# A change to a kernel

A Trainium2 kernel in Tile. Each change is traced through the code before it is run; then its result is given, and at the end why.

## The inputs

The reference program's inputs, by name, type and shape:

~~~text
x: float32 [4, 64, 128, 128]
L0_conv_in_proj_w: float32 [256, 64]
L0_conv_conv_w: float32 [128, 4]
L0_conv_conv_b: float32 [128]
L0_conv_x_proj_w: float32 [36, 128]
L0_conv_dt_proj_w: float32 [128, 4]
L0_conv_dt_proj_b: float32 [128]
L0_conv_A_log: float32 [128, 16]
L0_conv_D: float32 [128]
L0_conv_out_proj_w: float32 [64, 128]
L0_conv_proj_w: float32 [64, 64]
L0_conv_proj_b: float32 [64]
L0_conv_ln_g: float32 [64]
L0_conv_ln_b: float32 [64]
L1_conv_w1: float32 [8, 8, 8]
L1_conv_b1: float32 [8, 8]
L1_conv_w2: float32 [8, 8, 8]
L1_conv_b2: float32 [8, 8]
L2_conv_conv1_w: float32 [64, 64, 3, 3]
L2_conv_conv1_b: float32 [64]
L2_conv_bn1_g: float32 [64]
L2_conv_bn1_b: float32 [64]
L2_conv_bn1_m: float32 [64]
L2_conv_bn1_v: float32 [64]
L2_conv_conv2_w: float32 [64, 64, 3, 3]
L2_conv_conv2_b: float32 [64]
L2_conv_bn2_g: float32 [64]
L2_conv_bn2_b: float32 [64]
L2_conv_bn2_m: float32 [64]
L2_conv_bn2_v: float32 [64]
L2_conv_eca_w: float32 [1, 1, 3]
L3_conv_conv1_w: float32 [64, 64, 3, 3]
L3_conv_conv1_b: float32 [64]
L3_conv_conv2_w: float32 [64, 64, 3, 3]
L3_conv_conv2_b: float32 [64]
L3_conv_ln1_w: float32 [64]
L3_conv_ln1_b: float32 [64]
L3_conv_ln2_w: float32 [64]
L3_conv_ln2_b: float32 [64]
L3_conv_in_proj_w: float32 [256, 64]
L3_conv_conv1d_w: float32 [128, 1, 4]
L3_conv_conv1d_b: float32 [128]
L3_conv_x_proj_w: float32 [132, 128]
L3_conv_dt_proj_w: float32 [128, 4]
L3_conv_dt_proj_b: float32 [128]
L3_conv_A_log: float32 [128, 64]
L3_conv_D_param: float32 [128]
L3_conv_out_proj_w: float32 [64, 128]
L3_conv_fc1_w: float32 [256, 64]
L3_conv_fc1_b: float32 [256]
L3_conv_dw_w: float32 [256, 1, 3, 3]
L3_conv_dw_b: float32 [256]
L3_conv_fc2_w: float32 [64, 256]
L3_conv_fc2_b: float32 [64]
~~~

## The kernel

This version passes the check below.

~~~python
import math
from contextlib import ExitStack
import numpy as np
import concourse.bass as bass
import concourse.tile as tile
from concourse import mybir
from concourse._compat import with_exitstack
F32 = mybir.dt.float32
AF = mybir.ActivationFunctionType
ALU = mybir.AluOpType
AX = mybir.AxisListType
PSUM = bass.MemoryType.PSUM
DRAM = bass.MemoryType.DRAM
P = 128
B, C, HH, WW = 4, 64, 128, 128
HW = HH * WW
TC = 1024
NH = TC // 512
DI = 128
NUM, SIZE = 4, 32
NQ, DD = 4, 32
ND = DI // DD
SET6 = "natural_log_exp_and_others"
G = 16
NS_SIGN, NS_INV, N_SQUARE = 44, 36, 12
RTOL = 10.0 * 128 * 2.0 ** -23
LAMBD = 0.01
def _const_table():
    eye = np.eye(P)
    half = np.kron(np.eye(2), np.ones((C, C)))
    j2 = half / C
    c = np.arange(P)
    shift = [half * (c[:, None] - c[None, :] + 1 == k) for k in range(3)]
    p8, p16, p32 = np.arange(8), np.arange(16), np.arange(32)
    zak = np.kron(np.exp(-2j * np.pi * np.outer(p8, p8) / 8), np.eye(16))
    perm = np.kron(np.eye(8), np.eye(16)[(-p16) % 16])
    ang = 2 * np.pi * np.outer(p16, p16) / 16
    hart = np.kron(np.eye(8), np.cos(ang) + np.sin(ang))
    back = np.einsum(
        "pm,rn->prmn",
        np.exp(-2j * np.pi * np.outer(p8, p8) / 8) / np.sqrt(8.0),
        np.exp(-1j * ang),
    ).reshape(P, P) / (16.0 * np.sqrt(8.0))
    back = np.concatenate([back, back], axis=1)
    k32 = 2 * np.pi * np.outer(p32, p32) / 32
    cos, sin = np.tile(np.cos(k32), (4, 1)), np.tile(np.sin(k32), (4, 1))
    n, y = c[:, None] // SIZE, c[None, :] // SIZE
    dist = (SIZE * ((y - n) % NUM) + c[None, :] % SIZE - P / 2.0) ** 2
    side = np.arange(64, P + 1)[None, :]
    parts = {
        "eye": eye,
        "cent": eye - j2,
        "j2": j2,
        "sh0": shift[0],
        "sh1": shift[1],
        "sh2": shift[2],
        "zre": zak.real,
        "zim": zak.imag,
        "perm": perm,
        "hart": hart,
        "bre": back.real,
        "bim": -back.imag,
        "cos": cos,
        "nsin": -sin,
        "sin": sin,
        "cps": cos + sin,
        "smc": sin - cos,
        "cms": cos - sin,
        "dist": dist,
        "kcol": ((c - P / 2.0) ** 2)[:, None],
        "iarea": np.repeat(1.0 / (side * side), P, axis=0),
        "ones": np.ones((P, P)),
        "sel": np.tile(np.eye(DD), (NQ, 1)),
        "neye": -eye,
    }
    off, at = {}, 0
    for k, v in parts.items():
        off[k] = (at, at + v.shape[1])
        at += v.shape[1]
    return np.concatenate(list(parts.values()), axis=1).astype(np.float32), off
_CONST, _OFF = _const_table()
def _halves(ap, t0):
    return [ap[:, t0 + 512 * h : t0 + 512 * (h + 1)] for h in range(NH)]
class _Consts:
    def __init__(self, nc, pool, cst):
        w = _CONST.shape[1]
        self.t = pool.tile([P, w], F32, name="cst")
        nc.sync.dma_start(self.t, cst)
    def __getattr__(self, k):
        a, b = _OFF[k]
        return self.t[:, a:b]
def _dup(nc, pool, ap, name, eng=None):
    t = pool.tile([P, ap.shape[1]], F32, name=name)
    for h in range(2):
        (eng or nc.sync).dma_start(t[64 * h : 64 * (h + 1)], ap)
    return t
def _rstd(nc, out, in_, eps):
    nc.scalar.activation(out, in_, AF.Ln, bias=eps)
    nc.scalar.activation(out, out, AF.Exp, scale=-0.5)
class _Mamba:
    def __init__(self, ctx, tc, K, nst, w):
        nc = self.nc = tc.nc
        self.K, self.nst, self.ng = K, nst, nst // NQ
        cp = self.cp = ctx.enter_context(tc.tile_pool(name="mc", bufs=1))
        self.wp = ctx.enter_context(tc.tile_pool(name="mw", bufs=2))
        self.dram = ctx.enter_context(tc.tile_pool(name="md", bufs=2, space=DRAM))
        self.bp = ctx.enter_context(tc.tile_pool(name="mb", bufs=1, space=PSUM))
        self.misc = ctx.enter_context(tc.tile_pool(name="mm", bufs=2, space=PSUM))
        wx = _dup(nc, cp, w["in_wT"][:, :DI], "wx")
        self.taps = []
        for k in range(2):
            cw = cp.tile([P, DI], F32, name=f"cw{k}")
            for h in range(2):
                nc.sync.dma_start(
                    cw[64 * h : 64 * (h + 1)],
                    w["conv_wT"][2 * k + h : 2 * k + h + 1, :].to_broadcast([64, DI]),
                )
            tap = cp.tile([P, DI], F32, name=f"tap{k}")
            nc.vector.tensor_mul(tap, wx, cw)
            self.taps.append(tap)
        self.wz = cp.tile([P, DI], F32, name="wz")
        nc.vector.memset(self.wz, 0.0)
        nc.sync.dma_start(self.wz[64:], w["in_wT"][:, DI:])
        wbc = cp.tile([P, 2 * nst], F32, name="wbc")
        nc.sync.dma_start(wbc, w["xp_bcT"])
        self.spread = cp.tile([P, 2 * self.ng, NQ, DD], F32, name="spread")
        nc.vector.tensor_copy(
            self.spread.rearrange("p g q e -> p (g q) e"), wbc.unsqueeze(2).to_broadcast([P, 2 * nst, DD])
        )
        xpd = cp.tile([4, DI], F32, name="xpd")
        nc.sync.dma_start(xpd, w["xp_dt"])
        dtw = cp.tile([4, DI], F32, name="dtw")
        nc.sync.dma_start(dtw, w["dt_wT"])
        pm = self.pm()
        nc.tensor.matmul(pm[:, :DI], xpd, dtw, start=True, stop=True)
        self.wdt = cp.tile([P, DI], F32, name="wdt")
        nc.vector.tensor_copy(self.wdt, pm[:, :DI])
        cols = {}
        for k in ("conv_b", "dt_b", "D"):
            cols[k] = cp.tile([P, 1], F32, name=f"col_{k}")
            nc.sync.dma_start(cols[k], w[k])
        self.conv_b, self.dt_b = cols["conv_b"], cols["dt_b"]
        self.dD = cp.tile([P, P], F32, name="dD")
        nc.vector.tensor_scalar(self.dD, K.eye, cols["D"], None, ALU.mult)
        self.A = cp.tile([P, ND, self.ng], F32, name="A")
        with nc.allow_non_contiguous_dma(reason="the states on the partitions"):
            for q in range(NQ):
                for j in range(ND):
                    nc.sync.dma_start(
                        self.A[DD * q : DD * (q + 1), j, :],
                        w["A_log"][DD * j : DD * (j + 1), :].rearrange("e (g q) -> e g q", q=NQ)[:, :, q],
                    )
        nc.scalar.activation(self.A, self.A, AF.Exp)
        nc.vector.tensor_scalar_mul(self.A, self.A, -1.0)
        self.state = cp.tile([P, ND, self.ng], F32, name="state")
    def pm(self):
        return self.misc.tile([P, 512], F32, name="pm", tag="pm")
    def mm(self, pairs):
        pm = self.pm()
        for i, (l, r) in enumerate(pairs):
            self.nc.tensor.matmul(pm, l, r, start=i == 0, stop=i == len(pairs) - 1)
        return pm
    def t(self, name, bufs=None, w=TC):
        return self.wp.tile([P, w], F32, name=name, tag=name, bufs=bufs)
    def prepare(self, c, S, before_silu=None):
        nc, K = self.nc, self.K
        cols = [slice(512 * h, 512 * (h + 1)) for h in range(NH)]
        xc, sz = c["xc"], c["sz"] = self.t("xc"), self.t("sz")
        for h in range(NH):
            a = 512 * h
            pm = self.mm([(self.taps[0], S[:, a : a + 512]), (self.taps[1], S[:, a + 2 : a + 514])])
            nc.scalar.activation(xc[:, cols[h]], pm, AF.Identity, bias=self.conv_b)
            yield
        for h in range(NH):
            pm = self.mm([(self.wz, S[:, 512 * h + 2 : 512 * h + 514])])
            nc.scalar.copy(sz[:, cols[h]], pm)
            yield
        if before_silu:
            before_silu()
        nc.scalar.activation(xc, xc, AF.Silu)
        nc.scalar.activation(sz, sz, AF.Silu)
        nc.scalar.preload_act_table_set(SET6)
        yield
        pos, e, l, u = (self.t(k, 1) for k in ("pos", "e", "l", "u"))
        for h in range(NH):
            pm = self.mm([(self.wdt, xc[:, cols[h]])])
            nc.scalar.activation(e[:, cols[h]], pm, AF.Abs, bias=self.dt_b)
            nc.scalar.activation(pos[:, cols[h]], pm, AF.Relu, bias=self.dt_b)
            yield
        nc.scalar.activation(e, e, AF.Exp, scale=-1.0)
        nc.scalar.activation(l, e, AF.Ln, bias=1.0)
        nc.gpsimd.tensor_scalar(u, e, 1.0, 1.0, ALU.add, ALU.subtract)
        yield
        for h in range(NH):
            k = cols[h]
            pm = self.mm([(K.eye, e[:, k]), (K.neye, u[:, k]), (K.eye, l[:, k]), (K.eye, pos[:, k])])
            nc.scalar.copy(l[:, k], pm)
            yield
        d2 = self.dram.tile([2, DI, TC], F32, name="d2", tag="d2")
        nc.sync.dma_start(d2[0], l)
        nc.gpsimd.tensor_mul(u, l, xc)
        nc.sync.dma_start(d2[1], u)
        yield
        c["dl"], c["du"] = [], []
        for j in range(ND):
            for i, (k, bufs) in enumerate((("dl", 6), ("du", 6))):
                t = self.t(k, bufs)
                nc.sync.dma_start(
                    t, d2[i, DD * j : DD * (j + 1), :].unsqueeze(0).to_broadcast([NQ, DD, TC])
                )
                c[k].append(t)
        yield
    def _spread(self, k, xc, out):
        for h in range(NH):
            self.nc.tensor.matmul(
                out(h),
                self.spread[:, k].rearrange("p q e -> p (q e)"),
                xc[:, 512 * h : 512 * (h + 1)],
                start=True,
                stop=True,
            )
    def _C(self, c, g):
        cb = self.t("cb", 2)
        for h in range(NH):
            pm = self.mm([(self.spread[:, self.ng + g].rearrange("p q e -> p (q e)"), c["xc"][:, 512 * h : 512 * (h + 1)])])
            self.nc.scalar.copy(cb[:, 512 * h : 512 * (h + 1)], pm)
        return cb
    def _B(self, c, g):
        b = self.bp.tile([P, TC], F32, name="bb", tag="bb")
        self._spread(g, c["xc"], lambda h: b[:, 512 * h : 512 * (h + 1)])
        return b
    def _sums(self, c, g, hcs):
        nc, K = self.nc, self.K
        cols = [slice(512 * h, 512 * (h + 1)) for h in range(NH)]
        if g == 0:
            c["y"] = self.bp.tile([P, TC], F32, name="y", tag="y")
        for k in cols:
            if g == 0:
                for j in range(ND):
                    e = slice(DD * j, DD * (j + 1))
                    nc.tensor.matmul(c["y"][e, k], self.dD[:, e], c["xc"][:, k], start=True, stop=False)
            for j, hc in enumerate(hcs):
                nc.tensor.matmul(
                    c["y"][DD * j : DD * (j + 1), k], K.sel, hc[:, k], start=False, stop=g == self.ng - 1
                )
    def run(self, chunks, ahead, behind):
        nc = self.nc
        for c in chunks[:1]:
            for _ in ahead(c):
                pass
        owed = None
        for i, c in enumerate(chunks):
            if c.get("reset"):
                nc.gpsimd.memset(self.state, 0.0)
            def pieces():
                if i:
                    yield from behind(chunks[i - 1])
                if i + 1 < len(chunks):
                    yield from ahead(chunks[i + 1])
            side = pieces()
            b, cb = self._B(c, 0), self._C(c, 0)
            n = 0
            for g in range(self.ng):
                hcs = []
                nxt = None
                for j in range(ND):
                    da = self.t("da", 3)
                    nc.scalar.activation(da, c["dl"][j], AF.Exp, scale=self.A[:, j, g : g + 1])
                    bx = self.bp.tile([P, TC], F32, name="bx", tag="bx")
                    nc.vector.tensor_mul(bx, c["du"][j], b)
                    if j == ND - 1 and g + 1 < self.ng:
                        b = self._B(c, g + 1)
                    hs = self.t("hs", 7)
                    st = self.state[:, j, g : g + 1]
                    nc.vector.tensor_tensor_scan(hs, da, bx, st, ALU.mult, ALU.add)
                    nc.gpsimd.tensor_copy(st, hs[:, TC - 1 : TC])
                    nc.gpsimd.tensor_mul(hs, hs, cb)
                    hcs.append(hs)
                    if j == 0 and owed:
                        self._sums(*owed)
                    if j == 1 and g + 1 < self.ng:
                        nxt = self._C(c, g + 1)
                    n += 1
                    if n > 1:
                        for _ in range(self.per):
                            next(side, None)
                owed = c, g, hcs
                cb = nxt
            for _ in side:
                pass
        self._sums(*owed)
        for _ in behind(chunks[-1]):
            pass
    def gated(self, c):
        yg = self.t("yg", 1)
        self.nc.vector.tensor_mul(yg, c["y"], c["sz"])
        return yg
    def project(self, wT, y, plus=None):
        pm = self.pm()
        for h in range(NH):
            rows = slice(64 * h, 64 * (h + 1))
            if plus is not None:
                self.nc.tensor.matmul(pm[rows], self.K.eye[:, rows], plus, start=True, stop=False)
            self.nc.tensor.matmul(
                pm[rows], wT, y[:, 512 * h : 512 * (h + 1)], start=plus is None, stop=True
            )
        return pm
    def rstd(self, sq, eps):
        pv = self.mm([(self.K.j2, sq)])
        _rstd(self.nc, sq, pv, eps)
@with_exitstack
def layer0(ctx, tc, K, w, x, x1):
    nc = tc.nc
    m = _Mamba(ctx, tc, K, 16, w)
    m.per = 2
    cp, wp = m.cp, m.wp
    eps = cp.tile([P, 1], F32, name="eps")
    nc.vector.memset(eps, 1e-5)
    pw = cp.tile([64, 64], F32, name="pw")
    nc.sync.dma_start(pw, w["proj_w"])
    ow = cp.tile([64, DI], F32, name="ow")
    nc.sync.dma_start(ow, w["out_w"])
    pb = cp.tile([64, 1], F32, name="pb")
    nc.sync.dma_start(pb, w["proj_b"])
    pm = m.pm()
    nc.tensor.matmul(pm[:64, :64], pw, K.cent[:64, :64], start=True, stop=True)
    m1 = cp.tile([64, 64], F32, name="m1")
    nc.vector.tensor_copy(m1, pm[:64, :64])
    pm = m.pm()
    nc.tensor.matmul(pm[:, :64], ow, m1, start=True, stop=True)
    woT = cp.tile([P, 64], F32, name="woT")
    nc.vector.tensor_copy(woT, pm[:, :64])
    cent2 = cp.tile([64, P], F32, name="cent2")
    for h in range(2):
        nc.vector.tensor_copy(cent2[:, 64 * h : 64 * (h + 1)], K.cent[:64, :64])
    pm = m.pm()
    nc.tensor.matmul(pm[:, :1], cent2, pb, start=True, stop=True)
    ob = cp.tile([P, 1], F32, name="ob")
    nc.vector.tensor_copy(ob, pm[:, :1])
    lng = _dup(nc, cp, w["ln_g"], "lng")
    lnb = _dup(nc, cp, w["ln_b"], "lnb")
    finish = []
    def flush():
        while finish:
            finish.pop()()
    def ahead(c):
        b, t0 = c["at"]
        S = m.t("S", 2, TC + 2)
        for h, back in ((0, 3), (1, 2)):
            rows = S[64 * h : 64 * (h + 1)]
            lead = min(back, max(0, back - t0))
            if lead:
                if b:
                    nc.sync.dma_start(rows[:, :lead], x[b - 1, :, HW - lead :])
                else:
                    nc.gpsimd.memset(rows[:, :lead], 0.0)
            nc.sync.dma_start(rows[:, lead:], x[b, :, t0 - back + lead : t0 - back + TC + 2])
        c["res"] = m.t("res", 2, 512)
        for h, src in enumerate(_halves(x[b], t0)):
            nc.sync.dma_start(c["res"][64 * h : 64 * (h + 1)], src)
        yield from m.prepare(c, S, flush)
    def behind(c):
        yg = m.gated(c)
        yield
        pm = m.project(woT, yg)
        pc = m.t("pc", 2, 512)
        nc.scalar.activation(pc, pm, AF.Identity, bias=ob)
        o = m.t("o", 2, 512)
        nc.scalar.activation(o, pm, AF.Square, bias=ob)
        yield
        m.rstd(o, eps)
        yield
        nc.gpsimd.tensor_mul(o, pc, o)
        yield
        def last():
            nc.scalar.activation(o, o, AF.Silu, scale=lng, bias=lnb)
            nc.gpsimd.tensor_add(o, o, c["res"])
            b, t0 = c["at"]
            for h, dst in enumerate(_halves(x1[b], t0)):
                nc.sync.dma_start(dst, o[64 * h : 64 * (h + 1)])
        finish.append(last)
    chunks = [{"at": divmod(i * TC, HW), "reset": i == 0} for i in range(B * HW // TC)]
    m.run(chunks, ahead, behind)
    flush()
def _gradients(ctx, tc, K, x1, out):
    nc = tc.nc
    R = 32
    with tc.tile_pool(name="sob", bufs=2) as sp, tc.tile_pool(name="sobc", bufs=1) as sc, tc.tile_pool(
        name="sobp", bufs=1, space=PSUM
    ) as pp:
        best = sc.tile([P, B, HH // R], F32, name="best")
        for b in range(B):
            img = x1[b].rearrange("c (h r w) -> (c h) r w", h=2, w=C)
            for k in range(HH // R):
                r0 = k * R
                X = sp.tile([P, R + 2, C + 2], F32, name="X", tag="X")
                lo, hi = max(r0 - 1, 0), min(r0 + R + 1, HH)
                at = lo - (r0 - 1)
                nc.gpsimd.memset(X[:, :, 0:1], 0.0)
                nc.gpsimd.memset(X[:, :, C + 1 : C + 2], 0.0)
                if at:
                    nc.gpsimd.memset(X[:, 0:1, :], 0.0)
                if hi < r0 + R + 1:
                    nc.gpsimd.memset(X[:, R + 1 : R + 2, :], 0.0)
                nc.sync.dma_start(X[:, at : at + hi - lo, 1 : C + 1], img[:, lo:hi, :])
                up, mid, dn = X[:, 0:R, :], X[:, 1 : R + 1, :], X[:, 2 : R + 2, :]
                v = sp.tile([P, R, C + 2], F32, name="v", tag="v")
                nc.gpsimd.tensor_add(v, up, dn)
                nc.vector.scalar_tensor_tensor(v, mid, 2.0, v, ALU.mult, ALU.add)
                d = sp.tile([P, R, C + 2], F32, name="d", tag="d")
                nc.gpsimd.tensor_sub(d, dn, up)
                gx = sp.tile([P, R, C], F32, name="gx", tag="gx")
                nc.vector.tensor_sub(gx, v[:, :, 2:], v[:, :, :C])
                gy = sp.tile([P, R, C], F32, name="gy", tag="gy")
                nc.vector.tensor_add(gy, d[:, :, 2:], d[:, :, :C])
                nc.vector.scalar_tensor_tensor(gy, d[:, :, 1 : C + 1], 2.0, gy, ALU.mult, ALU.add)
                nc.scalar.activation(gx, gx, AF.Abs)
                nc.scalar.activation(gy, gy, AF.Abs)
                nc.gpsimd.tensor_add(gx, gx, gy)
                nc.vector.tensor_reduce(best[:, b, k : k + 1], gx, AX.XY, ALU.max)
        top = sc.tile([P, B], F32, name="top")
        nc.vector.tensor_reduce(top, best, AX.X, ALU.max)
        pt = pp.tile([B, P], F32, name="pt")
        nc.tensor.transpose(pt, top, K.eye)
        bmax = sc.tile([B, 1], F32, name="bmax")
        nc.vector.tensor_reduce(bmax, pt, AX.X, ALU.max)
        po = pp.tile([P, 1], F32, name="po")
        nc.tensor.matmul(po, K.ones[:B, :], bmax, start=True, stop=True)
        nc.vector.tensor_scalar_mul(out, po, 1.0 / B)
def _dual_window(tc, K, lm, nscale, r4):
    nc = tc.nc
    with ExitStack() as ctx:
        cp = ctx.enter_context(tc.tile_pool(name="dw", bufs=1))
        ip = ctx.enter_context(tc.tile_pool(name="dwi", bufs=2))
        pp = ctx.enter_context(tc.tile_pool(name="dwp", bufs=2, space=PSUM))
        ps1 = ctx.enter_context(tc.tile_pool(name="dws", bufs=2, space=PSUM))
        def col(name, n=1):
            return cp.tile([P, n], F32, name=name)
        def small(n):
            return ps1.tile([P, 8], F32, name="sm", tag="sm")[:, :n]
        win = col("win")
        nc.scalar.activation(win, K.kcol, AF.Exp, scale=nscale)
        pz = small(2)
        nc.tensor.matmul(pz[:, 0:1], K.zre, win, start=True, stop=True)
        nc.tensor.matmul(pz[:, 1:2], K.zim, win, start=True, stop=True)
        z = col("z", 2)
        nc.vector.tensor_copy(z, pz)
        z2 = col("z2", 2)
        nc.vector.tensor_mul(z2, z, z)
        d = col("d")
        nc.vector.tensor_add(d, z2[:, 0:1], z2[:, 1:2])
        nc.vector.tensor_scalar_max(d, d, 1e-30)
        nc.scalar.activation(d, d, AF.Sqrt)
        rd = col("rd")
        nc.vector.reciprocal(rd, d)
        ph = col("ph", 2)
        nc.vector.tensor_scalar(ph, z, rd, None, ALU.mult)
        nc.vector.tensor_scalar_mul(ph[:, 1:2], ph[:, 1:2], -1.0)
        pr = small(2)
        nc.tensor.matmul(pr, K.perm, ph, start=True, stop=True)
        ev, od = col("ev", 2), col("od", 2)
        nc.vector.tensor_add(ev, ph, pr)
        nc.vector.tensor_sub(od, ph, pr)
        c = col("c", 2)
        nc.vector.tensor_sub(c[:, 0:1], ev[:, 0:1], od[:, 1:2])
        nc.vector.tensor_add(c[:, 1:2], ev[:, 1:2], od[:, 0:1])
        nc.vector.tensor_scalar_mul(c, c, 0.5)
        km = cp.tile([P, P], F32, name="km")
        nc.vector.tensor_scalar(km, K.hart, d, None, ALU.mult)
        pk = pp.tile([P, 2, P], F32, name="pk", tag="pk")
        nc.tensor.transpose(pk[:, 0, :], km, K.eye)
        nc.vector.tensor_scalar(km, pk[:, 0, :], d, None, ALU.mult)
        k2 = cp.tile([P, P], F32, name="k2")
        pw = km
        for i in range(N_SQUARE):
            scr = ip.tile([P, P], F32, name="scr", tag="scr")
            s = ip.tile([P, 1], F32, name="s", tag="s")
            nc.scalar.activation(scr, pw, AF.Square, accum_out=s)
            pk = pp.tile([P, 2, P], F32, name="pk", tag="pk")
            nc.tensor.matmul(pk[:, 0, :], pw, pw, start=True, stop=True)
            pt = small(1)
            nc.tensor.matmul(pt, K.ones, s, start=True, stop=True)
            rs = ip.tile([P, 1], F32, name="rs", tag="rs")
            nc.vector.reciprocal(rs, pt)
            if i == 0:
                nc.vector.tensor_copy(k2, pk[:, 0, :])
            pw = ip.tile([P, P], F32, name="pw", tag="pw")
            nc.vector.tensor_scalar(pw, pk[:, 0, :], rs, None, ALU.mult)
        tr = col("tr", 2)
        for i, o in enumerate((k2, K.eye)):
            scr = ip.tile([P, P], F32, name="scr", tag="scr")
            nc.vector.tensor_mul(scr, pw, o)
            nc.vector.tensor_reduce(tr[:, i : i + 1], scr, AX.X, ALU.add)
        pt = small(2)
        nc.tensor.matmul(pt, K.ones, tr, start=True, stop=True)
        rn = col("rn")
        rt = col("rt")
        nc.vector.reciprocal(rt, pt[:, 1:2])
        nc.vector.tensor_mul(rn, rt, pt[:, 0:1])
        nc.scalar.activation(rn, rn, AF.Sqrt)
        nc.vector.tensor_scalar_mul(rn, rn, 1.001)
        nc.vector.reciprocal(rn, rn)
        nc.vector.tensor_scalar(km, km, rn, None, ALU.mult)
        tau = RTOL / 1.001
        i75 = cp.tile([P, 2, P], F32, name="i75")
        X = ip.tile([P, 2, P], F32, name="X", tag="X")
        for i, sg in enumerate((tau, -tau)):
            nc.vector.tensor_scalar_mul(i75[:, i, :], K.eye, 0.75)
            nc.vector.scalar_tensor_tensor(X[:, i, :], K.eye, sg, km, ALU.mult, ALU.add)
        for _ in range(NS_SIGN):
            py = pp.tile([P, 2, P], F32, name="pk", tag="pk")
            for i in range(2):
                nc.tensor.matmul(py[:, i, :], X[:, i, :], X[:, i, :], start=True, stop=True)
            Z = ip.tile([P, 2, P], F32, name="Z", tag="Z")
            nc.vector.scalar_tensor_tensor(Z, py, -0.25, i75, ALU.mult, ALU.add)
            px = pp.tile([P, 2, P], F32, name="pk", tag="pk")
            for i in range(2):
                nc.tensor.matmul(px[:, i, :], X[:, i, :], Z[:, i, :], start=True, stop=False)
                nc.tensor.matmul(px[:, i, :], Z[:, i, :], X[:, i, :], start=False, stop=True)
            X = ip.tile([P, 2, P], F32, name="X", tag="X")
            nc.vector.tensor_copy(X, px)
        pi, qi = cp.tile([P, P], F32, name="pi"), cp.tile([P, P], F32, name="qi")
        nc.vector.tensor_sub(qi, X[:, 0, :], X[:, 1, :])
        nc.vector.tensor_scalar_mul(qi, qi, 0.5)
        nc.vector.tensor_sub(pi, K.eye, qi)
        pk = pp.tile([P, 2, P], F32, name="pk", tag="pk")
        nc.tensor.matmul(pk[:, 0, :], km, pi, start=True, stop=False)
        nc.tensor.matmul(pk[:, 0, :], pi, km, start=False, stop=True)
        A = cp.tile([P, P], F32, name="A")
        nc.vector.scalar_tensor_tensor(A, pk[:, 0, :], 0.5, qi, ALU.mult, ALU.add)
        X = A
        for _ in range(NS_INV):
            py = pp.tile([P, 2, P], F32, name="pk", tag="pk")
            nc.tensor.matmul(py[:, 0, :], A, X, start=True, stop=True)
            Z = ip.tile([P, P], F32, name="Zi", tag="Zi")
            nc.vector.scalar_tensor_tensor(Z, py[:, 0, :], -0.5, K.eye, ALU.mult, ALU.add)
            px = pp.tile([P, 2, P], F32, name="pk", tag="pk")
            nc.tensor.matmul(px[:, 0, :], X, Z, start=True, stop=False)
            nc.tensor.matmul(px[:, 0, :], Z, X, start=False, stop=True)
            X = ip.tile([P, P], F32, name="Xi", tag="Xi")
            nc.vector.tensor_copy(X, px[:, 0, :])
        pu = small(2)
        nc.tensor.matmul(pu, pi, c, start=True, stop=True)
        nc.vector.tensor_copy(c, pu)
        pu = small(2)
        nc.tensor.matmul(pu, X, c, start=True, stop=True)
        fac = col("fac")
        nc.vector.tensor_scalar(fac, lm, -0.125, 0.5 * math.log(5.0) - 0.25 * math.log(2.0), ALU.mult, ALU.add)
        nc.scalar.activation(fac, fac, AF.Exp)
        nc.vector.tensor_mul(fac, fac, rn)
        nc.vector.tensor_mul(fac, fac, d)
        v = col("v", 2)
        nc.vector.tensor_scalar(v, pu, fac, None, ALU.mult)
        pr4 = small(NUM)
        for m in range(NUM):
            a = P - SIZE * m
            nc.tensor.matmul(pr4[:, m : m + 1], K.bre[:, a : a + P], v[:, 0:1], start=True, stop=False)
            nc.tensor.matmul(pr4[:, m : m + 1], K.bim[:, a : a + P], v[:, 1:2], start=False, stop=True)
        nc.vector.tensor_copy(r4, pr4)
@with_exitstack
def layer1(ctx, tc, K, w, x1, x2):
    nc = tc.nc
    cp = ctx.enter_context(tc.tile_pool(name="l1c", bufs=1))
    mg = cp.tile([P, 1], F32, name="mg")
    _gradients(ctx, tc, K, x1, mg)
    lm = cp.tile([P, 1], F32, name="lm")
    nc.scalar.activation(lm, mg, AF.Ln, scale=20.0 / (HH * WW))
    nscale = cp.tile([P, 1], F32, name="nscale")
    nc.scalar.activation(nscale, lm, AF.Exp, scale=0.5)
    nc.vector.tensor_scalar_mul(nscale, nscale, -math.pi / 25.0)
    amp = cp.tile([P, 1], F32, name="amp")
    nc.vector.tensor_scalar(amp, lm, 0.125, 0.25 * math.log(2.0) - 0.5 * math.log(5.0), ALU.mult, ALU.add)
    nc.scalar.activation(amp, amp, AF.Exp)
    r4 = cp.tile([P, NUM], F32, name="r4")
    _dual_window(tc, K, lm, nscale, r4)
    def outer(name, col_, tab):
        t = cp.tile([P, NUM, SIZE], F32, name=name)
        nc.vector.tensor_mul(
            t, tab.unsqueeze(1).to_broadcast([P, NUM, SIZE]), col_.unsqueeze(2).to_broadcast([P, NUM, SIZE])
        )
        return t
    fa = cp.tile([P, 2, NUM, SIZE], F32, name="fa")
    fb = cp.tile([P, 2, NUM, SIZE], F32, name="fb")
    rb = r4.unsqueeze(2).to_broadcast([P, NUM, SIZE])
    for t, i, tab in ((fa, 0, K.cos), (fa, 1, K.nsin), (fb, 0, K.cps), (fb, 1, K.smc)):
        nc.vector.tensor_mul(t[:, i], tab.unsqueeze(1).to_broadcast([P, NUM, SIZE]), rb)
    hm = cp.tile([P, NUM, SIZE], F32, name="hm")
    hmf = hm.rearrange("p y l -> p (y l)")
    nc.scalar.activation(hmf, K.dist, AF.Exp, scale=nscale)
    nc.vector.tensor_scalar(hmf, hmf, amp, None, ALU.mult)
    ga = cp.tile([P, 2, NUM, SIZE], F32, name="ga")
    lt = cp.tile([P, 2, SIZE, NUM, SIZE], F32, name="lt")
    for i, tab, rtab in ((0, K.cps, K.cos), (1, K.cms, K.sin)):
        nc.vector.tensor_mul(ga[:, i], hm, tab.unsqueeze(1).to_broadcast([P, NUM, SIZE]))
        for xx in range(NUM):
            nc.vector.tensor_mul(
                lt[:, i, :, xx, :],
                hm[:, xx, :].unsqueeze(2).to_broadcast([P, SIZE, SIZE]),
                rtab.unsqueeze(1).to_broadcast([P, SIZE, SIZE]),
            )
    NG = C // G
    w1 = cp.tile([P, NG, P], F32, name="w1")
    nc.sync.dma_start(w1, w["w1bd"].rearrange("g p q -> p g q"))
    w2 = cp.tile([P, NG, P], F32, name="w2")
    nc.sync.dma_start(w2, w["w2bd"].rearrange("g p q -> p g q"))
    b1 = cp.tile([P, NG], F32, name="b1")
    nc.sync.dma_start(b1, w["b1p"])
    b2 = cp.tile([P, NG, P], F32, name="b2")
    nc.sync.dma_start(b2.rearrange("p g q -> p (g q)"), w["b2r"].to_broadcast([P, NG * P]))
    xp = ctx.enter_context(tc.tile_pool(name="l1x", bufs=2))
    wp = ctx.enter_context(tc.tile_pool(name="l1w", bufs=1))
    pa = ctx.enter_context(tc.tile_pool(name="l1p", bufs=4, space=PSUM))
    MU = P // G
    for b in range(B):
        X = xp.tile([P, HH, C], F32, name="X1", tag="X1")
        nc.sync.dma_start(X, x1[b].rearrange("c (h r w) -> (c h) r w", h=2, w=C))
        for g in range(NG):
            ch = slice(g * G, (g + 1) * G)
            def ps():
                return pa.tile([P, 1024], F32, name="p1", tag="p1")
            Z = wp.tile([P, 2, P, G], F32, name="Z", tag="Z", bufs=2)
            for c0 in range(0, G, 4):
                p = ps().rearrange("p (c i m) -> p c i m", c=4, i=2)
                for c in range(4):
                    nc.tensor.matmul(
                        p[:, c], X[:, :, g * G + c0 + c], fa.rearrange("p i m k -> p (i m k)"), start=True, stop=True
                    )
                nc.vector.tensor_copy(Z[:, :, :, c0 : c0 + 4].rearrange("p i m c -> p c i m"), p)
            O = wp.tile([P, G, P], F32, name="O", tag="O")
            for k0 in range(0, G, 8):
                p = ps().rearrange("p (k n) -> p k n", k=8)
                for k in range(8):
                    rows = slice((k0 + k) * MU, (k0 + k + 1) * MU)
                    for i in range(2):
                        nc.tensor.matmul(
                            p[:, k],
                            Z[:, i, rows, :].rearrange("p m c -> p (m c)"),
                            fb[:, i].rearrange("p m k -> p (m k)"),
                            start=i == 0,
                            stop=i == 1,
                        )
                nc.scalar.copy(O[:, k0 : k0 + 8], p)
            O1 = wp.tile([P, G, P], F32, name="O1", tag="O1")
            for k0 in range(0, G, 8):
                p = ps().rearrange("p (k n) -> p k n", k=8)
                for k in range(0, 8, 4):
                    nc.tensor.matmul(p[:, k : k + 4], w1[:, g], O[:, k0 + k : k0 + k + 4], start=True, stop=True)
                nc.scalar.activation(O1[:, k0 : k0 + 8], p, AF.Relu, bias=b1[:, g : g + 1])
            xs = wp.tile([P, G, P], F32, name="xs", tag="xs")
            for k0 in range(0, G, 8):
                ks = slice(k0, k0 + 8)
                p = ps().rearrange("p (k n) -> p k n", k=8)
                for k in range(8):
                    nc.tensor.matmul(p[:, k], O1[:, k0 + k], w2[:, g], start=True, stop=True)
                nc.vector.tensor_add(xs[:, ks], p, b2[:, g].unsqueeze(1).to_broadcast([P, 8, P]))
                cl = wp.tile([P, 8, P], F32, name="cl", tag="cl")
                nc.vector.tensor_scalar(cl, xs[:, ks], -LAMBD, LAMBD, ALU.max, ALU.min)
                nc.gpsimd.tensor_sub(xs[:, ks], xs[:, ks], cl)
            V = wp.tile([P, 2, G, P], F32, name="V", tag="V", bufs=2)
            xr = xs.rearrange("p k (m c) -> p (k m) c", c=G)
            for c0 in range(0, G, 4):
                p = ps().rearrange("p (c i m) -> p c i m", c=4, i=2)
                for c in range(4):
                    nc.tensor.matmul(
                        p[:, c], xr[:, :, c0 + c], ga.rearrange("p i m k -> p (i m k)"), start=True, stop=True
                    )
                nc.scalar.copy(V[:, :, c0 : c0 + 4, :].rearrange("p i c m -> p c i m"), p)
            Vl = V.rearrange("p i c (y l) -> p i l y c", l=SIZE)
            Xl = X[:, :, ch].rearrange("p (y l) c -> p l y c", l=SIZE)
            for l0 in range(0, SIZE, 16):
                p = ps().rearrange("p (l y c) -> p l y c", l=16, y=NUM)
                for l in range(16):
                    for i in range(2):
                        nc.tensor.matmul(
                            p[:, l],
                            lt[:, i, l0 + l].rearrange("p x k -> p (x k)"),
                            Vl[:, i, l0 + l],
                            start=i == 0,
                            stop=i == 1,
                        )
                nc.vector.tensor_add(Xl[:, l0 : l0 + 16], Xl[:, l0 : l0 + 16], p)
        nc.sync.dma_start(x2[b].rearrange("c (h r w) -> (c h) r w", h=2, w=C), X)
def _blockdiag(w):
    o = np.zeros((C // G, P // G, G, P // G, G), w.dtype)
    for g in range(C // G):
        for m in range(P // G):
            for j in range(G // 8):
                o[g, m, 8 * j : 8 * j + 8, m, 8 * j : 8 * j + 8] = w[g * (G // 8) + j]
    return o.reshape(C // G, P, P)
def _layer1_weights(w1, b1, w2, b2):
    b1, b2 = b1.reshape(C // G, 1, G), b2.reshape(C // G, 1, G)
    rep = (C // G, P // G, G)
    return {
        "w1bd": _blockdiag(w1),
        "w2bd": _blockdiag(w2),
        "b1p": np.broadcast_to(b1, rep).reshape(C // G, P).T,
        "b2r": np.broadcast_to(b2, rep).reshape(1, -1),
    }
RW = WW + 2
def _conv(tc, pool, W, src, done):
    nc = tc.nc
    for r in range(0, HH, 4):
        p = pool.tile([P, 4, WW], F32, name="cv", tag="cv")
        for k in range(9):
            dy, dx = divmod(k, 3)
            nc.tensor.matmul(
                p, W[:, k, :], src[:, r + dy : r + dy + 4, dx : dx + WW], start=k == 0, stop=k == 8
            )
        done(r, p)
@with_exitstack
def layer2_convs3(ctx, tc, K, w, w3, x2, x3, t3):
    nc = tc.nc
    cp = ctx.enter_context(tc.tile_pool(name="l2c", bufs=1))
    wp = ctx.enter_context(tc.tile_pool(name="l2w", bufs=3))
    cv = ctx.enter_context(tc.tile_pool(name="l2p", bufs=6, space=PSUM))
    sm = ctx.enter_context(tc.tile_pool(name="l2s", bufs=1, space=PSUM))
    wts = []
    for src in (w["c1"], w["c2"], w3["c1"], w3["c2"]):
        t = cp.tile([P, 9, P], F32, name=f"cw{len(wts)}")
        nc.gpsimd.memset(t, 0.0)
        for h in range(2):
            nc.sync.dma_start(t[64 * h : 64 * (h + 1), :, 64 * h : 64 * (h + 1)], src)
        wts.append(t)
    eps = cp.tile([P, 1], F32, name="eps2")
    nc.vector.memset(eps, 1e-5)
    norms = []
    for i in "12":
        g, b, m, v, cb = (
            _dup(nc, cp, w[k], f"{k}_") for k in (f"bn{i}_g", f"bn{i}_b", f"bn{i}_m", f"bn{i}_v", f"c{i}_b")
        )
        _rstd(nc, v, v, eps)
        nc.vector.tensor_mul(g, g, v)
        nc.vector.tensor_sub(cb, cb, m)
        nc.vector.tensor_mul(cb, cb, g)
        nc.vector.tensor_add(cb, cb, b)
        norms.append((g, cb))
    bias3 = [_dup(nc, cp, w3[k], f"{k}3") for k in ("c1_b", "c2_b")]
    eca = cp.tile([P, 3], F32, name="eca")
    nc.sync.dma_start(eca, w["eca"].to_broadcast([P, 3]))
    band = cp.tile([P, P], F32, name="band")
    nc.vector.tensor_scalar(band, K.sh0, eca[:, 0:1], None, ALU.mult)
    nc.vector.scalar_tensor_tensor(band, K.sh1, eca[:, 1:2], band, ALU.mult, ALU.add)
    nc.vector.scalar_tensor_tensor(band, K.sh2, eca[:, 2:3], band, ALU.mult, ALU.add)
    bufs = []
    for i in range(2):
        t = cp.tile([P, HH + 2, RW], F32, name=f"img{i}")
        nc.gpsimd.memset(t[:, 0:1, :], 0.0)
        nc.gpsimd.memset(t[:, HH + 1 : HH + 2, :], 0.0)
        nc.gpsimd.memset(t[:, :, 0:1], 0.0)
        nc.gpsimd.memset(t[:, :, RW - 1 : RW], 0.0)
        bufs.append(t)
    a, bb = bufs
    ain, bin_ = (t[:, 1 : HH + 1, 1 : WW + 1] for t in bufs)
    def into(dst, func, scale, bias):
        def done(r, p):
            nc.scalar.activation(dst[:, r : r + 4, :], p, func, scale=scale, bias=bias)
        return done
    NSUM = HH // 2 + 1
    for pr in range(2):
        img2 = x2[2 * pr : 2 * pr + 2].rearrange("b c (r w) -> (b c) r w", w=WW)
        img3 = x3[2 * pr : 2 * pr + 2].rearrange("b c (r w) -> (b c) r w", w=WW)
        for r in range(0, HH, 32):
            nc.sync.dma_start(ain[:, r : r + 32, :], img2[:, r : r + 32, :])
        _conv(tc, cv, wts[0], a, into(bin_, AF.Relu, *norms[0]))
        _conv(tc, cv, wts[1], bb, into(ain, AF.Relu, *norms[1]))
        part = wp.tile([P, 2, NSUM], F32, name="part", tag="part")
        nc.vector.memset(part[:, 1, 0:1], 0.0)
        nc.vector.tensor_reduce(part[:, 0, 0:1], ain[:, HH // 2 :, WW // 2 :], AX.XY, ALU.add)
        for i in range(1, NSUM):
            j = HH // 2 - i
            nc.vector.tensor_reduce(part[:, 0, i : i + 1], ain[:, j, j:], AX.X, ALU.add)
            nc.vector.tensor_reduce(part[:, 1, i : i + 1], ain[:, j + 1 :, j], AX.X, ALU.add)
        add = wp.tile([P, NSUM], F32, name="add", tag="add")
        nc.vector.tensor_add(add, part[:, 0, :], part[:, 1, :])
        sq = wp.tile([P, NSUM], F32, name="sq", tag="sq")
        nc.vector.tensor_tensor_scan(sq, K.ones[:, :NSUM], add, 0.0, ALU.mult, ALU.add)
        nc.vector.tensor_mul(sq, sq, K.iarea)
        py = sm.tile([P, NSUM], F32, name="py", tag="py")
        nc.tensor.matmul(py, band, sq, start=True, stop=True)
        sg = wp.tile([P, NSUM], F32, name="sg", tag="sg")
        nc.scalar.activation(sg, py, AF.Sigmoid)
        nc.vector.tensor_mul(sg, sg, sq)
        gate = wp.tile([P, 1], F32, name="gate", tag="gate")
        nc.vector.tensor_reduce(gate, sg, AX.X, ALU.add)
        nc.vector.tensor_scalar_mul(gate, gate, 1.0 / NSUM)
        for r in range(0, HH, 8):
            rows = slice(r, r + 8)
            res = wp.tile([P, 8, WW], F32, name="res2", tag="res2")
            nc.sync.dma_start(res, img2[:, rows, :])
            nc.vector.scalar_tensor_tensor(res, ain[:, rows, :], gate, res, ALU.mult, ALU.add)
            nc.scalar.activation(ain[:, rows, :], res, AF.Relu)
            nc.sync.dma_start(img3[:, rows, :], ain[:, rows, :])
        _conv(tc, cv, wts[2], a, into(bin_, AF.Relu, 1.0, bias3[0]))
        tok = t3[2 * pr : 2 * pr + 2].rearrange("b c (r w) -> (b c) r w", w=WW)
        stage = {}
        def store(r, p):
            if r % 16 == 0:
                stage["t"] = wp.tile([P, 16, WW], F32, name="tok", tag="tok", bufs=2)
            nc.vector.tensor_scalar(stage["t"][:, r % 16 : r % 16 + 4, :], p, bias3[1], None, ALU.add)
            if r % 16 == 12:
                nc.sync.dma_start(tok[:, r - 12 : r + 4, :], stage["t"])
        _conv(tc, cv, wts[3], bb, store)
@with_exitstack
def layer3_mamba(ctx, tc, K, w, t3, x3, s3, n3):
    nc = tc.nc
    m = _Mamba(ctx, tc, K, 64, w)
    m.per = 1
    cp = m.cp
    eps = cp.tile([P, 1], F32, name="eps3")
    nc.vector.memset(eps, 1e-5)
    woT = cp.tile([P, 64], F32, name="woT")
    nc.sync.dma_start(woT, w["out_wT"])
    g1, b1, g2, b2 = (_dup(nc, cp, w[k], f"{k}_") for k in ("ln1_w", "ln1_b", "ln2_w", "ln2_b"))
    def centred(x, out):
        pm = m.mm([(K.cent, x)])
        nc.scalar.copy(out[0], pm)
        nc.scalar.activation(out[1], pm, AF.Square)
    last = {}
    def ahead(c):
        b, t0 = c["at"]
        X = m.t("X", 2)
        if t0:
            nc.sync.dma_start(X[:64], t3[b, :, t0 - 1 : t0 - 1 + TC])
        else:
            nc.gpsimd.memset(X[:64, 0:1], 0.0)
            nc.sync.dma_start(X[:64, 1:], t3[b, :, : TC - 1])
        nc.sync.dma_start(X[64:], t3[b, :, t0 : t0 + TC])
        c["tr"], c["xr"] = m.t("tr", 2, 512), m.t("xr", 2, 512)
        for h in range(NH):
            nc.sync.dma_start(c["tr"][64 * h : 64 * (h + 1)], _halves(t3[b], t0)[h])
            nc.sync.dma_start(c["xr"][64 * h : 64 * (h + 1)], _halves(x3[b], t0)[h])
        yield
        S = m.t("S", 2, TC + 2)
        if t0:
            nc.gpsimd.tensor_copy(S[:, :2], last["S"][:, TC : TC + 2])
        else:
            nc.gpsimd.memset(S[:, :2], 0.0)
        for h in range(NH):
            xs, sq = m.t("nxc", 2, 512), m.t("nsq", 2, 512)
            centred(X[:, 512 * h : 512 * (h + 1)], (xs, sq))
            yield
            m.rstd(sq, eps)
            yield
            cols = S[:, 2 + 512 * h : 514 + 512 * h]
            nc.gpsimd.tensor_mul(cols, xs, sq)
            nc.gpsimd.tensor_scalar(cols, cols, g1, b1, ALU.mult, ALU.add)
            yield
        if not t0:
            nc.gpsimd.memset(S[:64, 2:3], 0.0)
        last["S"] = S
        yield from m.prepare(c, S)
    def behind(c):
        yg = m.gated(c)
        yield
        tr = c["tr"]
        pm = m.project(woT, yg, tr)
        nc.scalar.copy(tr, pm)
        yield
        nc.gpsimd.tensor_add(c["xr"], c["xr"], tr)
        xs, o = m.t("nxc", 2, 512), m.t("o", 2, 512)
        centred(tr, (xs, o))
        yield
        m.rstd(o, eps)
        yield
        nc.gpsimd.tensor_mul(o, xs, o)
        nc.gpsimd.tensor_scalar(o, o, g2, b2, ALU.mult, ALU.add)
        b, t0 = c["at"]
        for h in range(NH):
            nc.sync.dma_start(_halves(s3[b], t0)[h], c["xr"][64 * h : 64 * (h + 1)])
            nc.sync.dma_start(_halves(n3[b], t0)[h], o[64 * h : 64 * (h + 1)])
        yield
    chunks = [{"at": (b, t0), "reset": t0 == 0} for b in range(B) for t0 in range(0, HW, TC)]
    m.run(chunks, ahead, behind)
@with_exitstack
def layer3_ffn(ctx, tc, K, w, n3, s3, out):
    nc = tc.nc
    R = 16
    HR = (R + 2) // 2
    cp = ctx.enter_context(tc.tile_pool(name="ffc", bufs=1))
    wp = ctx.enter_context(tc.tile_pool(name="ffw", bufs=2))
    hp = ctx.enter_context(tc.tile_pool(name="ffp", bufs=2, space=PSUM))
    dp = ctx.enter_context(tc.tile_pool(name="ffd", bufs=4, space=PSUM))
    op = ctx.enter_context(tc.tile_pool(name="ffo", bufs=2, space=PSUM))
    f1 = cp.tile([P, 2, 2, P], F32, name="f1")
    nc.vector.memset(f1, 0.0)
    for h in range(2):
        nc.sync.dma_start(f1[64 * h : 64 * (h + 1), h], w["fc1_wT"].rearrange("c (t q) -> c t q", t=2))
    f2 = cp.tile([P, 2, 64], F32, name="f2")
    nc.sync.dma_start(f2, w["fc2_wT"].rearrange("(t q) c -> q t c", t=2))
    cols = {}
    for k in ("fc1_b", "dw_b"):
        cols[k] = cp.tile([P, 2], F32, name=f"ff_{k}")
        nc.sync.dma_start(cols[k], w[k].rearrange("(t q) o -> q (t o)", t=2))
    dww = cp.tile([P, 2, 9], F32, name="dww")
    nc.sync.dma_start(dww, w["dw_w"].rearrange("(t q) k -> q t k", t=2))
    diag = cp.tile([P, 2, 9, P], F32, name="diag")
    for t in range(2):
        for k in range(9):
            nc.vector.tensor_scalar(diag[:, t, k, :], K.eye, dww[:, t, k : k + 1], None, ALU.mult)
    b2 = _dup(nc, cp, w["fc2_b"], "fc2b_")
    for b in range(B):
        nimg = n3[b].rearrange("c (r w) -> c r w", w=WW)
        simg = s3[b].rearrange("c (r w) -> c r w", w=WW)
        oimg = out[b].rearrange("c (r w) -> c r w", w=WW)
        for r0 in range(0, HH, R):
            N = wp.tile([P, HR, WW], F32, name="N", tag="N")
            rng = []
            if r0 == 0:
                nc.vector.memset(N[:64, 0:1, :], 0.0)
            if r0 + R == HH:
                nc.vector.memset(N[64:, HR - 1 : HR, :], 0.0)
            for h in range(2):
                lo, hi = r0 - 1 + h * HR, r0 - 1 + (h + 1) * HR
                a, e = max(lo, 0), min(hi, HH)
                rng.append((a - lo, e - lo))
                nc.sync.dma_start(N[64 * h : 64 * (h + 1), a - lo : e - lo, :], nimg[:, a:e, :])
            res = wp.tile([P, R // 2, WW], F32, name="res3", tag="res3")
            for q in range(R // 4):
                h, k = q % 2, q // 2
                nc.sync.dma_start(
                    res[64 * h : 64 * (h + 1), 4 * k : 4 * k + 4, :], simg[:, r0 + 4 * q : r0 + 4 * q + 4, :]
                )
            g = []
            for t in range(2):
                himg = wp.tile([P, R + 2, RW], F32, name=f"h{t}", tag=f"h{t}")
                nc.gpsimd.memset(himg[:, :, 0:1], 0.0)
                nc.gpsimd.memset(himg[:, :, RW - 1 : RW], 0.0)
                if r0 == 0:
                    nc.gpsimd.memset(himg[:, 0:1, :], 0.0)
                if r0 + R == HH:
                    nc.gpsimd.memset(himg[:, R + 1 : R + 2, :], 0.0)
                for h in range(2):
                    a, e = rng[h]
                    while a < e:
                        n = min(3, e - a)
                        ph = hp.tile([P, 3, WW], F32, name="ph", tag="ph")
                        nc.tensor.matmul(ph[:, :n, :], f1[:, h, t, :], N[:, a : a + n, :], start=True, stop=True)
                        nc.vector.tensor_scalar(
                            himg[:, h * HR + a : h * HR + a + n, 1 : WW + 1],
                            ph[:, :n, :],
                            cols["fc1_b"][:, t : t + 1],
                            None,
                            ALU.add,
                        )
                        a += n
                gt = wp.tile([P, R, WW], F32, name=f"g{t}", tag=f"g{t}")
                for r in range(0, R, 4):
                    pd = dp.tile([P, 4, WW], F32, name="pd", tag="pd")
                    for k in range(9):
                        dy, dx = divmod(k, 3)
                        nc.tensor.matmul(
                            pd,
                            diag[:, t, k, :],
                            himg[:, r + dy : r + dy + 4, dx : dx + WW],
                            start=k == 0,
                            stop=k == 8,
                        )
                    nc.scalar.activation(gt[:, r : r + 4, :], pd, AF.Gelu, bias=cols["dw_b"][:, t : t + 1])
                g.append(gt)
            o = wp.tile([P, R // 2, WW], F32, name="o3", tag="o3")
            for k in range(R // 8):
                po = op.tile([P, 4, WW], F32, name="po", tag="po")
                for h in range(2):
                    r = 4 * (2 * k + h)
                    for t in range(2):
                        nc.tensor.matmul(
                            po[64 * h : 64 * (h + 1)], f2[:, t, :], g[t][:, r : r + 4, :], start=t == 0, stop=t == 1
                        )
                rows = slice(4 * k, 4 * k + 4)
                nc.vector.scalar_tensor_tensor(o[:, rows, :], po, b2, res[:, rows, :], ALU.add, ALU.add)
            for q in range(R // 4):
                h, k = q % 2, q // 2
                nc.sync.dma_start(
                    oimg[:, r0 + 4 * q : r0 + 4 * q + 4, :], o[64 * h : 64 * (h + 1), 4 * k : 4 * k + 4, :]
                )
def _col(v):
    return v.reshape(-1, 1)
def _mamba_weights(i, pre, conv_w, conv_b, dt_b, d):
    r = i[pre + "dt_proj_w"].shape[1]
    xp = i[pre + "x_proj_w"]
    return {
        "in_wT": i[pre + "in_proj_w"].T,
        "conv_wT": conv_w.reshape(DI, 4).T,
        "conv_b": _col(conv_b),
        "xp_dt": xp[:r],
        "xp_bcT": xp[r:].T,
        "dt_wT": i[pre + "dt_proj_w"].T,
        "dt_b": _col(dt_b),
        "D": _col(d),
        "A_log": i[pre + "A_log"],
    }
def _weights(i):
    a, c, d = "L0_conv_", "L2_conv_", "L3_conv_"
    w0 = _mamba_weights(i, a, i[a + "conv_w"], i[a + "conv_b"], i[a + "dt_proj_b"], i[a + "D"])
    w0 |= {
        "proj_w": i[a + "proj_w"],
        "out_w": i[a + "out_proj_w"],
        "proj_b": _col(i[a + "proj_b"]),
        "ln_g": _col(i[a + "ln_g"]),
        "ln_b": _col(i[a + "ln_b"]),
    }
    w1 = _layer1_weights(*(i["L1_conv_" + k] for k in ("w1", "b1", "w2", "b2")))
    def conv(v):
        return v.transpose(1, 2, 3, 0).reshape(C, 9, C)
    w2 = {"c1": conv(i[c + "conv1_w"]), "c2": conv(i[c + "conv2_w"]), "eca": i[c + "eca_w"].reshape(1, 3)}
    for k in "12":
        w2[f"c{k}_b"] = _col(i[f"{c}conv{k}_b"])
        for s in "gbmv":
            w2[f"bn{k}_{s}"] = _col(i[f"{c}bn{k}_{s}"])
    w3 = _mamba_weights(i, d, i[d + "conv1d_w"], i[d + "conv1d_b"], i[d + "dt_proj_b"], i[d + "D_param"])
    w3 |= {
        "c1": conv(i[d + "conv1_w"]),
        "c2": conv(i[d + "conv2_w"]),
        "out_wT": i[d + "out_proj_w"].T,
        "fc1_wT": i[d + "fc1_w"].T,
        "fc2_wT": i[d + "fc2_w"].T,
        "dw_w": i[d + "dw_w"].reshape(-1, 9),
    }
    for k in ("ln1_w", "ln1_b", "ln2_w", "ln2_b", "fc1_b", "dw_b", "fc2_b"):
        w3[k] = _col(i[d + k])
    w3["c1_b"], w3["c2_b"] = _col(i[d + "conv1_b"]), _col(i[d + "conv2_b"])
    return {"l0": w0, "l1": w1, "l2": w2, "l3": w3}
@with_exitstack
def kernel_body(ctx, tc, w, cst, x, out):
    nc = tc.nc
    kp = ctx.enter_context(tc.tile_pool(name="const", bufs=1))
    K = _Consts(nc, kp, cst)
    dp = ctx.enter_context(tc.tile_pool(name="dram", bufs=1, space=DRAM))
    x1, x2, x3, t3, s3, n3 = (
        dp.tile([B, C, HW], F32, name=f"d_{n}") for n in ("x1", "x2", "x3", "t3", "s3", "n3")
    )
    layer0(tc, K, w["l0"], x, x1)
    layer1(tc, K, w["l1"], x1, x2)
    layer2_convs3(tc, K, w["l2"], w["l3"], x2, x3, t3)
    layer3_mamba(tc, K, w["l3"], t3, x3, s3, n3)
    layer3_ffn(tc, K, w["l3"], n3, s3, out)
def kernel(**inputs):
    import concourse.bacc as bacc
    from concourse.bass_utils import run_bass_kernel_spmd
    i = {k: np.asarray(v) for k, v in inputs.items()}
    nc = bacc.Bacc("TRN2", target_bir_lowering=False, num_devices=1)
    arrays = {}
    def given(name, a):
        arrays[name] = np.ascontiguousarray(a)
        return nc.dram_tensor(name, a.shape, F32, kind="ExternalInput").ap()
    x = given("in_x", i["x"].reshape(B, C, HW))
    cst = given("in_const", _CONST)
    w = {
        layer: {k: given(f"in_{layer}_{k}", a) for k, a in group.items()}
        for layer, group in _weights(i).items()
    }
    out = nc.dram_tensor("out_0", (B, C, HW), F32, kind="ExternalOutput").ap()
    with tile.TileContext(nc) as tc:
        kernel_body(tc, w, cst, x, out)
    r = run_bass_kernel_spmd(nc, [arrays], core_ids=[0])
    return r.results[0]["out_0"].reshape(B, C, HH, WW)
~~~

## The check

Each version is built for the chip and then run in the instruction-level simulator with its race detector on. The run must end, and the outputs must be finite and agree with the reference within bounds. A version can fail by a data race, a semaphore race, a deadlock, NaN or inf, wrong values, a read of memory that it has not written, or a refusal by the build. The simulator fills memory that was never written with NaN and refuses most reads of bytes that still belong to an earlier tile. Tile gives a tile its slot at its first write; tiles of one tag take their slots in the order in which the code first writes them, while other ready work may be reordered; a deadlock over slots is found when the kernel is built.

## Change 1, to the kernel above

~~~diff
--- before.py
+++ after.py
@@ -100,6 +100,7 @@
 class _Mamba:
     def __init__(self, ctx, tc, K, nst, w):
         nc = self.nc = tc.nc
+        self.tc = tc
         self.K, self.nst, self.ng = K, nst, nst // NQ
         cp = self.cp = ctx.enter_context(tc.tile_pool(name="mc", bufs=1))
         self.wp = ctx.enter_context(tc.tile_pool(name="mw", bufs=2))
@@ -173,13 +174,18 @@
             yield
         for h in range(NH):
             pm = self.mm([(self.wz, S[:, 512 * h + 2 : 512 * h + 514])])
-            nc.scalar.copy(sz[:, cols[h]], pm)
-            yield
-        if before_silu:
-            before_silu()
-        nc.scalar.activation(xc, xc, AF.Silu)
-        nc.scalar.activation(sz, sz, AF.Silu)
-        nc.scalar.preload_act_table_set(SET6)
+            at = nc.scalar.copy(sz[:, cols[h]], pm)
+            if h < NH - 1:
+                yield
+        tc = self.tc
+        with tc.high_priority():
+            if before_silu:
+                at = before_silu(at)
+            for t in (xc, sz):
+                with tc.issue_after(at.ins):
+                    at = nc.scalar.activation(t, t, AF.Silu)
+            with tc.issue_after(at.ins):
+                nc.scalar.preload_act_table_set(SET6)
         yield
         pos, e, l, u = (self.t(k, 1) for k in ("pos", "e", "l", "u"))
         for h in range(NH):
@@ -340,9 +346,10 @@
     lng = _dup(nc, cp, w["ln_g"], "lng")
     lnb = _dup(nc, cp, w["ln_b"], "lnb")
     finish = []
-    def flush():
+    def flush(at=None):
         while finish:
-            finish.pop()()
+            at = finish.pop(0)(at)
+        return at
     def ahead(c):
         b, t0 = c["at"]
         S = m.t("S", 2, TC + 2)
@@ -372,12 +379,14 @@
         yield
         nc.gpsimd.tensor_mul(o, pc, o)
         yield
-        def last():
-            nc.scalar.activation(o, o, AF.Silu, scale=lng, bias=lnb)
+        def last(at):
+            with tc.issue_after(at.ins) if at else ExitStack():
+                at = nc.scalar.activation(o, o, AF.Silu, scale=lng, bias=lnb)
             nc.gpsimd.tensor_add(o, o, c["res"])
             b, t0 = c["at"]
             for h, dst in enumerate(_halves(x1[b], t0)):
                 nc.sync.dma_start(dst, o[64 * h : 64 * (h + 1)])
+            return at
         finish.append(last)
     chunks = [{"at": divmod(i * TC, HW), "reset": i == 0} for i in range(B * HW // TC)]
     m.run(chunks, ahead, behind)
~~~

### Trace

**Step 1. Hunks in order.**
- `self.tc = tc` in `_Mamba.__init__`: one Python attribute, no memory.
- `prepare`: the second `sz` copy's result is kept in `at`, and the yield after the last `h` goes. `before_silu`, the two Silus and the table preload move into `tc.high_priority()`, chained by `tc.issue_after`. Buffers touched: `xc`, `sz` (tag bufs 2), and tag `pm` (2 banks) through the moved yield.
- `flush(at=None)`: pops from the front, passes `at` through, returns it.
- `last(at)`: the Silu on `o` goes under `issue_after` when `at` is set; it returns that Silu.

No pool, shape, bank or index changes.

**Step 2. Python names on every path.** In `prepare`, NH = 2. For h=0 `at` is the first copy, then yield; for h=1 `at` is the second copy, no yield. So `at` is always bound. In layer 3 `m.prepare(c, S)` has `before_silu=None`, so `at` stays the copy. In layer 0, `before_silu` is `flush`, called with the copy. For chunk 0 and chunk 1, is `finish` empty, and what returns? Chunk 0's `ahead` runs before any `behind`. Chunk 1's runs in trip i=0, where `if i:` skips `behind`. The loop body is skipped and `return at` gives the same copy. For chunk 2 (trip i=1) `behind(chunks[0])` appended `last`, so `finish.pop(0)(at)` returns the `o` Silu. `last` has `return at`, so no None reaches `at.ins` in `prepare`.

At the end `flush()` starts with None. `with tc.issue_after(at.ins) if at else ExitStack():` parses as one conditional expression, and `ExitStack` is imported. The loop variable `t` in `for t in (xc, sz)` shadows nothing later used; `self.t` is an attribute, and the later lambda-free generator uses `self.t(k, 1)`.

**Step 3. Does a yield lie inside a context?** That would leave high priority or an edge active for the main loop's work. The `with tc.high_priority()` block closes before the next `yield`; `last` is a plain function. Both contexts open and close within one `next(side)`.

**Step 4. Edges against data dependencies.** `issue_after` adds only a NoSync edge on the same engine. Could it stand in for a wait that is needed? The edges for a middle chunk are: copy of `sz[:, 512:1024]` → Silu of `o`; Silu `o` → Silu `xc`; Silu `xc` → Silu `sz`; Silu `sz` → preload. In none does the later instruction read or overwrite what its direct predecessor wrote. The real dependencies are `xc` on its two Identity activations, `sz` on its two copies, `o` on the gpsimd multiply. They come from access tracking and remain separate. For layer 3 and chunks 0 and 1 the first edge is copy `sz` → Silu `xc`, again disjoint tiles. In the final flush the two `o` tiles are different slots. So a NoSync edge never coincides with a data edge. All ends are on ScalarE, whose queue the Trainium skill's PSUM page calls strict FIFO, and order is all that these edges claim.

**Step 5. Cycle by the new edges?** Silu `xc` of chunk i+1 now waits to issue behind Silu `o` of chunk i-1. Does that `o` need anything from chunk i+1? Its chain is last `_sums` of i-1 → `gated` → `project` → `pc`, `o` → `rstd` → multiply. The last `_sums` is emitted at g=0, j=0 of chunk i, before any `next(side)`, and everything in the chain precedes chunk i+1's `prepare` in program order. Each new edge points from a later traced instruction to an earlier one, so these edges alone form no loop. Slots have to be joined in next.

**Step 6. Slots under high priority.** Does any instruction in the block first-write a tile? The Silus are in place on `xc`, `sz`, `o`; `tensor_add(o, o, c["res"])` is in place; the DMAs write `x1`, a DRAM tile in a bufs=1 pool with its own name. None claims a rotating slot, so high priority cannot make one tag's slot be taken ahead of another that it needs.

`xc` for chunk i+1 takes the slot of chunk i-1. That tile's last readers are `_C`, `_B` and the g=0 diagonal matmuls of i-1, which do not depend on chunk i+1. `o` for chunk i-1 is freed by its two stores. Chunk i's `o` is the other slot of two, and chunk i+1's comes after the flush that released i-1. At the end, chunks 62 and 63 hold both `o` and both `res` slots at once: exactly 2, then FIFO popping finishes 62 first.

**Step 7. The missing yield.** Layer 0: 4 yields in `behind`, and `prepare` goes from 12 to 11, so 16 becomes 15. There are 16 trips and 15 × 2 = 30 `next` calls, so the side work ends around n=9 in either form, in g=2. Layer 3: 5 + 7 + 11 = 23 yields against 63 calls. Neither spills.

Does the shift reach `y` (bufs 1)? `gated` of i-1 is emitted at n=2, in g=0, and the new `y` is first written at g=1, j=0; the moved yield lies later than `gated`. `dl`/`du` have 6 slots and need 4 per chunk, so chunk i+1's third and fourth tiles wait for chunk i's j=0 and j=1 readers in the last group. Those readers depend on chunk i only. The loads are emitted ahead of them, as held work. The readers need `da`, `bx`, `hs`, none of which waits on the next chunk's loads.

`pm`: the second `sz` pm is written and copied inside one piece, and no `pm` is held open over a yield.

**Step 8. Operands and tables.** Silu on `o` keeps its `[P,1]` `lng`, `lnb` and SBUF tile. The preload now stays behind the Silus. The ScalarE page says that a back-end pass puts a load before every activation needing one, so moving Silus between Exp and Ln work costs switches, not values. The code relies on `high_priority` existing and on `.ins`; the printed lines do not show either definition.

**Step 9. Stores to `x1`.** The final `flush()` is still called before layer 1 is traced, so every column block of `x1` is written before `_gradients` reads it; chunks 62 and 63 store different `t0`. Reversing pop order changes no address.

**Step 10. Weighing.** No fault was found. The riskiest new relation is Silu `xc` of chunk i+1 tied behind Silu `o` of chunk i-1 under raised priority. It closes because `yield from behind(chunks[i - 1])` is traced before `yield from ahead(chunks[i + 1])`, and nothing in the block takes a slot. The remaining doubt is a scheduling deadlock from the changed priorities, or a builder refusal of a new call. The forecast is a pass.

Verdict before the run: it passes the check (chance of passing: 88 in 100).

### Result

The version passed the check. It also gave the right result on a Trainium2 chip.

## Why change 1 passed

A near version produced NaN or inf:

~~~text
NonfiniteError: d_x1_62 has 4096 nan elements, 1.4705882352941175%
~~~

From that version to this one:

~~~diff
--- before.py
+++ after.py
@@ -181,5 +181,5 @@
         with tc.high_priority():
             if before_silu:
-                at = before_silu(at) or at
+                at = before_silu(at)
             for t in (xc, sz):
                 with tc.issue_after(at.ins):
@@ -348,5 +348,7 @@
     finish = []
     def flush(at=None):
-        return finish.pop()(at) if finish else None
+        while finish:
+            at = finish.pop(0)(at)
+        return at
     def ahead(c):
         b, t0 = c["at"]
~~~

The easiest place to break is the end of layer 0. In every earlier round `finish` holds at most one closure when `flush` runs. In the last trip `behind(chunks[62])` appends one, but no `ahead` follows to flush it, and `behind(chunks[-1])` appends chunk 63's. The final `flush()` meets two, and `while finish:` runs both.

The near version's `return finish.pop()(at) if finish else None` runs one, the newest, so chunk 62 never stores to `x1`. Its place is b=3, t0=14336; in the half-image view that is h=1, rows 96 to 111. `_gradients` with R=32 first meets it at k=2, which reads rows 63 to 96: 128 × 34 × 64 = 278528 elements, with row 96 missing for 64 channels × 64 = 4096. That is 1.4706%, exactly the message.

The deciding rules are the code's queue count and the check's NaN fill of unwritten memory. The `issue_after` chain adds order on ScalarE only, and the edges point to earlier traced instructions. The block under `high_priority` takes no rotating slot.

The trace in hindsight. The forecast was right. Step 9 decided it, with step 6 supplying the count: chunks 62 and 63 are both pending at the end, and the final `flush()` stores both. Step 9 rested on the drain without quoting `while finish:`, the line the near version lacks. Recounted: 15 yields in layer 0 against 30 calls, 23 against 63 in layer 3, two `o` and two `res` slots. The result settles step 8's doubt about `high_priority` and `.ins`, and step 10's doubt about a deadlock from changed priorities.

To carry over. When a change rewrites how deferred closures are drained, count the pending entries at the final call as well as in a middle round, and check that each one's DRAM stores are traced before the next layer reads.
